# A change to a kernel

A Trainium2 kernel in raw Bass. Each change is traced through the code before it is run; then its result is given, and at the end why.

## The inputs

The reference program's inputs, by name, type and shape:

~~~text
x: float32 [64, 32, 512]
ctx_1024: float32 [64, 257, 512]
mask_Bx1x1xS2_fk0: float32 [64, 1, 1, 257]
L0_xattn_Wq: float32 [512, 512]
L0_xattn_bq: float32 [512]
L0_xattn_Wk: float32 [512, 512]
L0_xattn_bk: float32 [512]
L0_xattn_Wv: float32 [512, 512]
L0_xattn_bv: float32 [512]
L0_xattn_Wo: float32 [512, 512]
L0_xattn_bo: float32 [512]
L0_attn_in_proj_w: float32 [512, 2048]
L0_attn_conv_w: float32 [1024, 1, 4]
L0_attn_conv_b: float32 [1024]
L0_attn_x_proj_w: float32 [1024, 33]
L0_attn_dt_w: float32 [1024]
L0_attn_dt_b: float32 [1024]
L0_attn_A_log: float32 [1024, 16]
L0_attn_D: float32 [1024]
L0_attn_out_proj_w: float32 [1024, 512]
L0_ffn_w1: float32 [2048, 512]
L0_ffn_b1: float32 [2048]
L0_ffn_w2: float32 [512, 2048]
L0_ffn_b2: float32 [512]
~~~

## The kernel

This version passes the check below. Parts that the changes do not touch are left out, as marked.

~~~python
from contextlib import ExitStack
import concourse.bass as bass
import numpy as np
from concourse import mybir
P = 128
ALU = mybir.AluOpType
ACT = mybir.ActivationFunctionType
AX = mybir.AxisListType
F32 = mybir.dt.float32
BF16 = mybir.dt.bfloat16
RMAX = bass.bass_isa.ReduceOp.max
B, S, D = 64, 32, 512
KEYS = 257
H, DEPTH = 16, 32
DI, NS, TAPS = 1024, 16, 4
FF = 2048
DC, IC, FC = D // P, DI // P, FF // P
BT = P // S
NT = B // BT
HC = P // DEPTH
KF = 2 * P
# ... lines 22 to 28 left out
def wait(engine, semaphore, value):
    if isinstance(value, int) and value <= 0:
        return
    engine.wait_ge(semaphore, value)
def perceiver_kernel(nc, x, ctx_kv, mask, Wq, bq, Wk, bk, Wv, bv, Wo, bo, Win, conv_w, conv_b, Wx,
# ... lines 34 to 37 left out
    vlast_dram = nc.dram_tensor("vlast_dram", [B, D], F32, kind="Internal").ap()
    bcd_dram = nc.dram_tensor("bcd_dram", [2 * NS + 1, P], F32, kind="Internal").ap()
    x2_dram = nc.dram_tensor("x2_dram", [NT * P, D], F32, kind="Internal").ap()
    xn3_dram = nc.dram_tensor("xn3_dram", [P, DC, NT * P], F32, kind="Internal").ap()
    sw2_dram = nc.dram_tensor("sw2_dram", [1, D], F32, kind="Internal").ap()
    w1q_dram = nc.dram_tensor("w1q_dram", [FF, D], BF16, kind="Internal").ap()
    w2q_dram = nc.dram_tensor("w2q_dram", [D, FF], BF16, kind="Internal").ap()
    with ExitStack() as ctx:
        def sem(name):
            return ctx.enter_context(nc.semaphore(name))
        bank = [ctx.enter_context(nc.psum_tensor(f"bank{i}", [P, 512], F32)) for i in range(8)]
        def keep(name, shape, dt=F32):
            return ctx.enter_context(nc.sbuf_tensor(name, shape, dt))
        idf = keep("idf", [P, P])
        idb = keep("idb", [P, P], BF16)
        xmax = keep("xmax", [P, 4])
        fs = keep("fs", [P, 8, FC])
# ... lines 55 to 57 left out
        def sb(name, shape, dt=F32):
            taken[0] += -(-4 * int(np.prod(shape[1:])) // 32) * 32
            return first.enter_context(nc.sbuf_tensor(name, shape, dt))
        wq_sb = sb("wq_sb", [P, DC, D])
        wk_sb = sb("wk_sb", [P, DC, D])
        wv_sb = sb("wv_sb", [P, DC, D])
        wo_sb = sb("wo_sb", [P, DC, D])
        win_sb = sb("win_sb", [P, DC, 2 * DI])
        wx_sb = sb("wx_sb", [P, IC, 2 * NS + 1])
        wout_sb = sb("wout_sb", [P, IC, D])
        bo_sb = sb("bo_sb", [P, D])
# ... lines 69 to 71 left out
        A_sb = sb("A_sb", [P, IC, NS])
        consts = sb("consts", [P, 4])
        x1 = sb("x1", [P, D])
# ... lines 75 to 77 left out
        xs = sb("xs", [P, IC, P])
# ... lines 79 to 81 left out
        bcd = sb("bcd", [2 * NS + 1, P])
        before_rows = taken[0]
        BC = sb("BC", [P, 2 * NS + 1, P])
        x2 = sb("x2", [P, D])
        stats = sb("stats", [P, 3, 12])
        ln_out = sb("ln_out", [P, 3, D])
        before_attention = taken[0]
        ctx_sb = sb("ctx_sb", [P, 2, D])
# ... lines 90 to 96 stand in the diff
        Pr = sb("Pr", [P, DC, KEYS])
        PT = sb("PT", [P, 2, DC, P])
        PTl = sb("PTl", [DC, DC, P])
        Qd = sb("Qd", [P, DC, BT, P])
        oT = sb("oT", [P, DC, P])
        soft = sb("soft", [P, 3, DC])
        x_sb = sb("x_sb", [P, D])
        xbo = sb("xbo", [P, D])
        xnT = sb("xnT", [P, DC, P])
        dA = sb("dA", [P, 2, NS * BT, S])
        hb = sb("hb", [P, NS, P])
        xpad = hb[:].rearrange("p n q -> p (n q)")[:, 0:IC * BT * (S + TAPS - 1)].rearrange(
            "p (e s) -> p e s", s=S + TAPS - 1)
# ... lines 110 to 114 left out
        wstage = [staging.enter_context(nc.sbuf_tensor("wstage0", [P, WORDS], F32))]
        staging.enter_context(nc.sbuf_tensor("between", [P, (before_rows - before_mamba) // 4 - WORDS], F32))
        wstage.append(staging.enter_context(nc.sbuf_tensor("wstage1", [P, WORDS], F32)))
        staging.close()
        second = ExitStack()
        def sc(name, shape, dt=F32):
            return second.enter_context(nc.sbuf_tensor(name, shape, dt))
        h_sb = sc("h_sb", [P, FC, NT * P])
        spacer = before_attention + 256 - 4 * FC * NT * P
        sc("spacer", [P, spacer // 4])
        w1qT = sc("w1qT", [P, DC, FF], BF16)
        w2qT = sc("w2qT", [P, FC, D], BF16)
        w1q = sc("w1q", [P, FC, D], BF16)
        second.close()
        third = ExitStack()
        def sd(name, shape, dt=F32):
            return third.enter_context(nc.sbuf_tensor(name, shape, dt))
        sd("below", [P, FC * NT * P + spacer // 4 + FC * D])
        hq = sd("hq", [P, 2, FC, P], BF16)
        xblk = sd("xblk", [P, DC, TB])
        xq = sd("xq", [P, NT * P // TB, DC, TB], BF16)
        fmx = sd("fmx", [P, NT * FC // 4])
        third.close()
        w2q = h_sb[:, 0:2, :].rearrange("p a b -> p (a b)").bitcast(BF16).rearrange("p (j f) -> p j f", f=FF)
        tail = w1qT[:, :, :].rearrange("p a b -> p (a b)").bitcast(F32).rearrange("p (n d) -> p n d", d=D)
        srow, brow = tail[:, 0, :], tail[:, 1, :]
        x2r, orow = tail[:, 2:6, :], tail[:, 6:8, :]
        kv_loaded = sem("kv_loaded")
        early_loaded = sem("early_loaded")
        w_loaded = sem("w_loaded")
        setup_own = sem("setup_own")
# ... lines 146 to 161 left out
        ctxT_copied = sem("ctxT_copied")
        k_psum = sem("k_psum")
        k_copied = sem("k_copied")
        kcol_copied = sem("kcol_copied")
        v_psum = sem("v_psum")
        v_copied = sem("v_copied")
# ... lines 168 to 170 left out
        scored = sem("scored")
# ... lines 172 to 174 left out
        pt_psum = sem("pt_psum")
        pt_copied = sem("pt_copied")
        pt1_copied = sem("pt1_copied")
        o_psum = sem("o_psum")
        o_copied = sem("o_copied")
# ... lines 180 to 200 left out
        bcd_copied = sem("bcd_copied")
# ... lines 202 to 226 left out
        wq_loaded = [sem("w1q_loaded"), sem("w2q_loaded")]
# ... lines 228 to 249 left out
        out_stored = [sem("out_stored0"), sem("out_stored1")]
        block = ctx.enter_context(nc.Block())
        SCANS = [{"p": range(0, 4)},
                 {"a": range(4, 5), "b": range(5, 6), "c": range(6, 9), "d": range(9, 12)},
# ... lines 254 to 267 stand in the diff
            part.q_product(0)
            part.q_spread(0)
            part.scores(0, 0, 0, 0)
            part.scores(0, 0, 0, 1)
            def interval(ta, tm, tail, more):
                for b in range(BT):
                    following = ta is not None and (b < BT - 1 or more)
                    g = ta * BT + b if ta is not None else None
                    last = ta is None
                    start = b == 0 and tm is not None
                    def place(name):
                        if tm is not None:
                            part.decays(tm, DECAYS.get((b, name), ()))
                            part.scans(tm, SCANS[b].get(name, ()))
# ... lines 282 to 287 left out
                    if start:
                        part.mamba_pad(tm)
                        if tail:
                            part.mamba_gated(tm - 1)
                        part.mamba_gate(tm, 0)
                    if b == 0 and ta is not None:
                        part.residual(ta)
                        if more:
                            part.load_x(ta + 1)
                    if ta is not None and b > 0:
                        part.scores(g, ta, b, 0)
                    if start:
                        if last:
                            part.weights_load()
                        if tail:
                            part.mamba_out(tm - 1, ta)
                    elif following:
# ... lines 305 to 307 left out
                    if ta is not None and b > 0:
                        part.scores(g, ta, b, 1)
                    place("a")
                    if ta is not None:
                        part.softmax(g)
                    if start:
# ... lines 314 to 339 stand in the diff
                            part.out_norm(tm - 1)
                        part.mamba_steps(tm)
                        if tail:
                            part.out_rows(tm - 1)
                        part.mamba_keep(tm)
                    if ta is not None:
                        part.weigh_values(g, ta, b)
                    if start:
# ... lines 348 to 358 stand in the diff
                    if ta is not None:
                        if b == BT - 1:
                            part.wo_product(ta, more)
                            if more:
                                part.q_product(ta + 1)
                    place("d")
                    if ta is not None and b == BT - 1:
# ... lines 366 to 370 left out
                        if tm is not None:
                            part.mamba_skip(tm)
                        if more:
# ... lines 374 to 376 left out
                        if more:
# ... lines 378 to 380 left out
                    elif b == BT - 1:
                        part.mamba_skip(tm)
# ... lines 383 to 398 left out
        class Part:
            def load_context(self, g): pass
            def weights_prepare(self, b, name): pass
            def weights_load(self): pass
# ... lines 403 to 409 stand in the diff
            def q_spread(self, t): pass
            def residual(self, t): pass
# ... lines 412 to 418 stand in the diff
            def mamba_norm(self, t): pass
            def mamba_rows(self, t): pass
            def mamba_transpose(self, t): pass
            def mamba_in(self, t): pass
            def mamba_pad(self, t): pass
# ... lines 424 to 430 stand in the diff
            def mamba_skip(self, t): pass
            def decays(self, t, chunks): pass
            def scans(self, t, steps): pass
            def mamba_gated(self, t): pass
            def mamba_out(self, t, ta): pass
            def out_sum(self, t): pass
            def out_norm(self, t): pass
            def out_rows(self, t): pass
            def out_transpose(self, t, now): pass
# ... lines 440 to 443 left out
        def wT_out(n):
            if n < FC:
                return w1qT[:, :, n * P:(n + 1) * P]
            j, q = (n - FC) // 4, (n - FC) % 4
            return w2qT[:, 4 * q:4 * (q + 1), j * P:(j + 1) * P]
        def weight_piece(w, i):
            if i < 2:
                return w[0][FF // 2 * i:FF // 2 * (i + 1), :].rearrange("(i p) d -> p i d", p=P)
            return w[1][D // 2 * (i - 2):D // 2 * (i - 1), :].rearrange("(j p) f -> p j f", p=P)
        def weight_rows(tile, i):
            return tile.rearrange("p (a b) -> p a b", b=D if i < 2 else FF)
# ... lines 455 to 458 left out
        def _(sp):
            with nc.allow_non_contiguous_dma(reason="small vectors, once"):
                sp.dma_start(idf[:], ident_f).then_inc(kv_loaded, 16)
# ... lines 462 to 467 left out
            class Loads(Part):
                def load_context(self, g):
                    wait(sp, ctxT_psum, 2 * g)
                    sp.dma_start(ctx_sb[:], ctx_kv[g, 0:KF, :].rearrange("(h p) d -> p h d", p=P)
                                 ).then_inc(ctx_loaded, 16)
                    wait(sp, mask_scaled, g)
                    sp.dma_start(maskb[:], mask_rows[g].partition_broadcast(P)).then_inc(mask_loaded, 16)
                def scores(self, g, t, b, half):
                    if half:
                        return
                    wait(sp, o_psum, g)
                    sp.dma_start(vlast[:], vlast_dram[bass.ds(g, 1), :].rearrange("o (m k) -> (o m) k", m=DC)
                                 ).then_inc(vlast_loaded, 16)
                def load_x(self, t):
                    wait(sp, xbo_ready, t)
                    wait(sp, ln_done[0], t)
# ... lines 484 to 490 stand in the diff
                    sp.dma_start(bcd_dram, bcd[:]).then_inc(bcd_stored, 16)
                    sp.wait_ge(bcd_stored, 16 * (t + 1))
                    apart(sp)
                    wait(sp, scan_step, 4 * IC * t)
                    sp.dma_start(BC[:, 2 * NS, :], bcd_dram[2 * NS].partition_broadcast(P)).then_inc(dtrow_loaded, 16)
                    sp.dma_start(BC[:, 0:2 * NS, :], bcd_dram[0:2 * NS].partition_broadcast(P)).then_inc(bc_loaded, 16)
# ... lines 497 to 508 left out
                        store_weight_piece(b - 1)
                    if name == "g":
                        store_weight_piece(3)
                def weights_load(self):
                    sp.wait_ge(wo_psum, NT)
                    sp.wait_ge(x1_ready, NT)
                    for i in range(4):
                        sp.wait_ge(wq_stored[i], 16)
                    sp.dma_start(w1q[:], w1q_dram.rearrange("(i p) d -> p i d", p=P)).then_inc(wq_loaded[0], 16)
                    sp.dma_start(w2q, w2q_dram.rearrange("(j p) f -> p j f", p=P)).then_inc(wq_loaded[1], 16)
                    with nc.allow_non_contiguous_dma(reason="small vectors, once"):
                        sp.dma_start(fs[:, 0, :], b1.rearrange("(i p) -> p i", p=P)).then_inc(b1_loaded, 16)
                        sp.dma_start(sw2_dram.rearrange("o (j p) -> p (o j)", p=P), fs[:, 3, 0:DC]
                                     ).then_inc(sw2_stored, 16)
            def load_weight_piece(i):
                wait(sp, w_quantised, 2 * (i - 1))
                sp.dma_start(weight_rows(wstage[i % 2][:], i), weight_piece((w1, w2), i)).then_inc(wf_loaded[i], 16)
            def store_weight_piece(i):
                sp.wait_ge(w_quantised, 2 * (i + 1))
                sp.dma_start(weight_piece((w1q_dram, w2q_dram), i), weight_rows(hb_words, i)).then_inc(wq_stored[i], 16)
            def rest_of_setup():
                sp.dma_start(wq_sb[:], Wq.rearrange("(c p) n -> p c n", p=P)).then_inc(early_loaded, 16)
                sp.dma_start(bo_sb[:], bo.partition_broadcast(P)).then_inc(early_loaded, 16)
                with nc.allow_non_contiguous_dma(reason="small vectors, once"):
# ... lines 533 to 539 left out
                    sp.dma_start(wx_sb[:], Wx.rearrange("(c p) n -> p c n", p=P)).then_inc(w_loaded, 16)
# ... lines 541 to 546 left out
            sp.wait_ge(wT_copied, 2 * FC)
# ... lines 548 to 554 left out
            sp.wait_ge(h_psum, NT * P // TB * FC)
# ... lines 556 to 571 left out
        def _(pe):
            pe.wait_ge(kv_loaded, 16 * KV_DMAS)
            pe.wait_ge(last_rows, 16)
            for c in range(DC):
                last = pe.transpose(bank[0][:, c * B:(c + 1) * B], ln_out[0:B, 0, c * P:(c + 1) * P], idf[0:B, 0:B])
# ... lines 577 to 586 left out
            class Products(Part):
                def kv_transpose(self, g, summed):
                    wait(pe, v_copied, 2 * g)
                    pe.wait_ge(ctx_loaded, 16 * (g + 1))
                    for h in range(2):
                        if h == 1:
                            wait(pe, x2_ready, summed)
                        for c in range(DC):
# ... lines 595 to 601 stand in the diff
                                last = pe.matmul(bank[2 + j][:, (m % 2) * KF:(m % 2 + 1) * KF],
# ... lines 603 to 609 stand in the diff
                                         start=(c == 0), stop=(c == DC - 1))
                    last.then_inc(v_psum, 1)
                def scores(self, g, t, b, half):
                    if b == 0 and not half:
                        pe.wait_ge(qd_ready, HC * (t + 1))
                    for m in (2 * half, 2 * half + 1):
                        pe.wait_ge(k_copied, DC * g + m + 1)
# ... lines 617 to 647 stand in the diff
                    first = isinstance(t, int) and t == 0
# ... lines 649 to 656 stand in the diff
                    if first:
                        for m in range(DC):
                            last = pe.matmul(bank[2][:], bqkv[:, 2, m:m + 1].broadcast_to([P, P]), wo_sb[:, m, :],
                                             start=False, stop=(m == DC - 1))
                    last.then_inc(wo_psum, 1)
                    if first:
                        for m in range(DC):
                            last = pe.matmul(bank[5][:], bqkv[:, 2, m:m + 1].broadcast_to([P, P]), wo_sb[:, m, :],
                                             start=(m == 0), stop=(m == DC - 1))
                        last.then_inc(bvo_psum, 1)
# ... lines 667 to 672 stand in the diff
                        last = pe.transpose(bank[3][:, c * P:(c + 1) * P], ln_out[:, 0, c * P:(c + 1) * P], idf[:])
                    last.then_inc(xnT_psum, 1)
                    pe.wait_ge(xnT_copied, t + 1)
                    for m in range(DC):
                        for c in range(DC):
# ... lines 678 to 680 left out
                def mamba_transpose(self, t):
                    pe.wait_ge(ln_done[1], t + 1)
                    wait(pe, zs_ready, 2 * t)
                    if not (isinstance(t, int) and t < 2):
                        pe.wait_ge(xn3T_copied, t - 1)
                    for c in range(DC):
                        last = pe.transpose(bank[6][:, c * P:(c + 1) * P], ln_out[:, 1, c * P:(c + 1) * P], idf[:])
# ... lines 688 to 693 left out
                                             xn2T[:, c, :], start=(c == 0), stop=(c == DC - 1))
                    last.then_inc(in_psum, 1)
                def mamba_in(self, t):
                    pe.wait_ge(xn2T_copied, t + 1)
                    self.in_product(0)
# ... lines 699 to 711 stand in the diff
                    pe.wait_ge(y_ready, t + 1)
                    pe.wait_ge(v_copied, 2 * (ta * BT + 1) if ta is not None else 2 * B)
                    for c in range(IC):
                        last = pe.matmul(bank[1][:], zs[:, c, :], wout_sb[:, c, :], start=(c == 0), stop=(c == IC - 1))
                    last.then_inc(out_psum, 1)
                def weights_transpose(self, i):
                    pe.wait_ge(wq_loaded[i], 16)
                    if i == 0:
                        pe.wait_ge(x1_ready, NT)
                        pe.wait_ge(bcd_copied, NT)
                    for n in range(FC * i, FC * (i + 1)):
                        if n >= 4:
                            pe.wait_ge(wT_copied, n - 3)
                        for k in range(4):
                            src = (w1q[:, n, k * P:(k + 1) * P] if n < FC
                                   else w2q[:, (n - FC) // 4, (4 * ((n - FC) % 4) + k) * P:(4 * ((n - FC) % 4) + k + 1) * P])
                            last = pe.transpose(bank[2 + n % 4][:, 64 * k:64 * (k + 1)].bitcast(BF16), src, idb[:])
                        last.then_inc(wT_psum, 1)
                def out_transpose(self, t, now):
                    pe.wait_ge(ln_done[2], t + 1)
                    pe.wait_ge(zs_ready, 2 * now + 2)
                    for c in range(DC):
                        last = pe.transpose(bank[6][:, c * P:(c + 1) * P], ln_out[:, 2, c * P:(c + 1) * P], idf[:])
                    last.then_inc(xn3T_psum, 1)
            schedule(Products(), pe)
            with pe.Fori(0, NT * P // TB) as i:
                pe.wait_ge(xq_step, 2 * i + 2)
                for f in range(FC):
                    pe.wait_ge(h_ready, FC * i + f + 1)
# ... lines 741 to 744 left out
            pe.wait_ge(h_ready, 8 + FC * (NT * P // TB))
            with pe.Fori(0, NT // 2) as i:
                for r in range(2):
                    pe.wait_ge(hq_ready, 2 * i + r + 1)
                    pe.wait_ge(row_step, 2 * i + r + 1)
                    for k in range(FC):
                        last = pe.matmul(bank[r][:], hq[:, r, k, :], w2qT[:, k, :], start=(k == 0), stop=(k == FC - 1))
                    last.then_inc(y_psum, 1)
        @block.scalar
        def _(act):
            act.wait_ge(kv_loaded, 16 * KV_DMAS)
            act.wait_ge(setup_pool, 2)
            class Functions(Part):
                def weights_transpose(self, i):
                    act.wait_ge(x1_ready, NT)
                    for n in range(FC * i, FC * (i + 1)):
                        act.wait_ge(wT_psum, n + 1)
# ... lines 762 to 767 stand in the diff
                    wait(act, qk_psum, DC * g)
                    for m in range(DC):
# ... lines 770 to 779 stand in the diff
                        act.activation(A_sb[:], A_sb[:], ACT.Exp).then_inc(setup_act, 1)
                def q_product(self, t):
                    act.wait_ge(xnT_psum, t + 1)
                    wait(act, q_psum, t)
                    act.copy(xnT[:].rearrange("p c q -> p (c q)"), bank[3][:]).then_inc(xnT_copied, 1)
                def softmax(self, g):
                    for m in range(DC):
                        act.wait_ge(scored, DC * g + m + 1)
                        act.activation(Pr[:, m, :], Pr[:, m, :], ACT.Exp, scale=-1.0, bias=soft[:, 0, m:m + 1],
                                       accum_out=soft[:, 1, m:m + 1]).then_inc(exp_done, 1)
                def normalise(self, g):
                    act.wait_ge(recip_done, g + 1)
                    for m in range(DC):
                        act.mul(Pr[:, m, :], Pr[:, m, :], soft[:, 2, m:m + 1]).then_inc(p_ready, 1)
                def weigh_values(self, g, t, b):
                    act.wait_ge(o_psum, g + 1)
                    if b == 0:
                        wait(act, wo_psum, t)
# ... lines 798 to 811 stand in the diff
                    act.wait_ge(xn2T_psum, t + 1)
                    wait(act, in_psum, 4 * t)
                    act.copy(xn2T[:].rearrange("p c q -> p (c q)"), bank[6][:]).then_inc(xn2T_copied, 1)
                def mamba_pad(self, t):
                    wait(act, scan_step, 4 * IC * t)
                    if isinstance(t, int) and t == 0:
                        act.wait_ge(wq_stored[3], 16)
                    for q in range(2):
                        act.wait_ge(in_psum, 4 * t + q + 1)
                        act.copy(xpad[:, 16 * q:16 * (q + 1), TAPS - 1:],
                                 bank[7 - q][:].rearrange("p (e s) -> p e s", s=S)).then_inc(xpad_ready, 1)
                def mamba_conv(self, t):
                    wait(act, y_ready, t)
                    act.wait_ge(xpad_ready, 2 * t + 2)
                    for c in range(IC):
                        act.activation(xs[:, c, :].rearrange("p (b s) -> p b s", s=S),
# ... lines 828 to 834 stand in the diff
                    if i == 0:
                        wait(act, out_psum, t)
                    act.wait_ge(in_psum, 4 * t + i + 3)
                    act.activation(zs[:, 4 * i:4 * (i + 1), :].rearrange("p e q -> p (e q)"), bank[7 - i][:],
                                   ACT.Silu).then_inc(zs_ready, 1)
                    if i == 1:
                        act.activation(consts[:, 1:2], consts[:, 0:1], ACT.Exp).then_inc(passed, 1)
# ... lines 842 to 850 left out
                def mamba_skip(self, t):
                    act.wait_ge(u_ready, 2 * (t + 1))
                    act.wait_ge(bcd_psum, t + 1)
                    for c in range(IC):
                        last = act.mul(xs[:, c, :], xs[:, c, :], chan[:, 3, c:c + 1])
                    last.then_inc(xsD_ready, 1)
                def decays(self, t, chunks):
                    if 0 in chunks:
                        act.wait_ge(dt_step, 10 * t + 10)
                    for c in chunks:
                        wait(act, scan_step, 4 * IC * t + (4 * (c - 2) + 2 if c >= 2 else 0))
                        for n in range(NS):
                            last = act.activation(
                                dA[:, c % 2, n * BT:(n + 1) * BT, 1:],
                                dt[:, c, :].rearrange("p (b s) -> p b s", s=S)[:, :, 1:],
                                ACT.Exp, scale=A_sb[:, c, n:n + 1])
                        last.then_inc(dA_ready, 1)
                def out_transpose(self, t, now):
# ... lines 869 to 871 left out
                    act.copy(xn3T[:].rearrange("p c q -> p (c q)"), bank[6][:]).then_inc(xn3T_copied, 1)
# ... lines 873 to 876 left out
            with act.Fori(0, NT * P // TB) as i:
                for f in range(FC):
                    act.wait_ge(h_psum, FC * i + f + 1)
                    act.activation(h_sb[:, f, bass.ds(i * TB, TB)], bank[f % 8][:], ACT.Relu,
                                   scale=fs[:, 5, f:f + 1], bias=fs[:, 7, f:f + 1]).then_inc(h_ready, 1)
            act.wait_ge(f_scaled, 2)
            act.wait_ge(h_ready, 8 + FC * (NT * P // TB))
            with act.Fori(0, NT // 2) as i:
                for r in range(2):
                    blk = h_sb[:, :, tile_rows(2 * i + r)]
                    act.activation(blk, blk, ACT.Identity, scale=fg[:, 6:7], bias=fg[:, 7:8]).then_inc(hr_step, 1)
        @block.gpsimd
        def _(pool):
# ... lines 890 to 898 left out
            class Side(Part):
                def kv_keys(self, g, t):
                    wait(pool, qk_psum, DC * g)
                    wait(pool, scored, DC * g)
                    pool.wait_ge(setup, 2)
                    pool.tensor_copy(KT[:, :, KF:KEYS], klastT[:, :, bass.ds(g, 1)]).then_inc(kcol_copied, 1)
                    pool.wait_ge(mask_loaded, 16 * (g + 1))
                    apart(pool)
                    pool.tensor_scalar(maskn[:], maskb[:], -NEG, 1.0, ALU.mult, ALU.mult).then_inc(mask_scaled, 1)
                def ln_q(self, t):
                    rstd(0, t)
                def residual(self, t):
# ... lines 911 to 915 left out
                    wait(pool, x1_ready, t)
# ... lines 917 to 919 left out
                def mamba_pad(self, t):
                    wait(pool, scan_step, 4 * IC * t)
# ... lines 922 to 928 left out
                def mamba_keep(self, t):
                    wait(pool, x2_stored, 16 * t)
                    wait(pool, ln_done[2], t)
# ... lines 932 to 945 left out
        def _(dve):
# ... lines 947 to 956 left out
            def layernorm_statistics(i, t, rows):
                dve.bn_stats(stats[:, i, 0:6], rows).then_inc(ln_stat[i], 1)
# ... lines 959 to 961 left out
            def layernorm_rows(i, t, rows, used, count):
                dve.wait_ge(ln_stat[i], 2 * t + 2)
                dve.wait_ge(ln_rstd[i], 2 * (t + 1))
                wait(dve, used, count)
                dve.tensor_scalar(ln_out[:, i, :], rows, stats[:, i, 6:7], stats[:, i, 9:10],
                                  ALU.subtract, ALU.mult).then_inc(ln_done[i], 1)
            def layernorm(i, t, rows, used, count):
                layernorm_statistics(i, t, rows)
                layernorm_rows(i, t, rows, used, count)
# ... lines 971 to 975 left out
            class Elementwise(Part):
# ... lines 977 to 987 left out
                def weights_max(self, i):
                    row, n = (1, FC // 2) if i < 2 else (3, DC // 2)
# ... lines 990 to 993 left out
                def weights_scale(self, i):
                    row, n = (1, FC // 2) if i < 2 else (3, DC // 2)
# ... lines 996 to 999 left out
                    rows = weight_rows(wstage[i % 2][:], i)
                    for k in range(n):
                        at = n * (i % 2) + k
                        dve.tensor_scalar(rows[:, k, :], rows[:, k, :], fs[:, row + 1, at:at + 1], ROUND,
                                          ALU.mult, ALU.add).then_inc(w_scaled, 1)
                def weights_round(self, i, half):
                    if half == 0:
                        dve.wait_ge(w_scaled, (FC // 2, FC, FC + DC // 2, FC + DC)[i])
                        if i > 0:
                            dve.wait_ge(wq_stored[i - 1], 16)
                        else:
                            dve.wait_ge(last_psum, 1)
                    part = slice(WORDS // 2 * half, WORDS // 2 * (half + 1))
                    dve.tensor_scalar(hb_words[:, part], wstage[i % 2][:, part], ROUND, 127.0,
# ... lines 1014 to 1019 stand in the diff
                def ln_q(self, t):
                    dve.wait_ge(x_loaded, 16 * (t + 1))
                    layernorm(0, t, x_sb[:], xnT_psum, t)
                    if isinstance(t, int) and t == 0:
# ... lines 1024 to 1030 left out
                def q_spread(self, t):
                    dve.wait_ge(q_psum, t + 1)
                    wait(dve, qk_psum, DC * BT * t)
                    for j in range(HC):
                        rows = slice(j * DEPTH, (j + 1) * DEPTH)
                        dve.tensor_tensor(
                            Qd[rows, :, :, j * S:(j + 1) * S],
                            bank[4][rows, :].rearrange("p (m b q) -> p m b q", m=DC, b=BT),
                            bqkv[rows, 0, :].unsqueeze(2).unsqueeze(3).broadcast_to([DEPTH, DC, BT, S]),
                            ALU.add).then_inc(qd_ready, 1)
                def scores(self, g, t, b, half):
                    if not half:
                        wait(dve, pt_psum, 3 * g)
                        dve.wait_ge(mask_scaled, g + 1)
                        apart(dve)
                    for m in (2 * half, 2 * half + 1):
                        dve.wait_ge(qk_psum, DC * g + m + 1)
                        apart(dve)
                        dve.tensor_tensor_reduce(Pr[:, m, :], bank[4 + m % 2][:, 0:KEYS], maskn[:], 1.0, HIGHEST,
                                                 ALU.add, ALU.min, soft[:, 0, m:m + 1]).then_inc(scored, 1)
# ... lines 1051 to 1059 stand in the diff
                    wait(dve, x1_kept, t)
                    dve.tensor_tensor(x1[:], bank[2][:], xbo[:], ALU.add).then_inc(x1_ready, 1)
                    if isinstance(t, int) and t == 0:
                        dve.wait_ge(bvo_psum, 1)
                        dve.wait_ge(xbo_ready, 1)
# ... lines 1065 to 1073 left out
                def mamba_conv(self, t):
                    dve.wait_ge(xpad_zeroed, t + 1)
                    for half in range(2):
                        for k in range(1, TAPS):
                            for c in range(4 * half, 4 * half + 4):
                                acc = xs[:, c, :].rearrange("p (b s) -> p b s", s=S)
                                src = xpad[:, c * BT:(c + 1) * BT, TAPS - 1 - k:TAPS - 1 - k + S]
                                tap = convw[:, c, TAPS - 1 - k:TAPS - k]
                                if k == 1:
                                    dve.wait_ge(tap_done, IC * t + c + 1)
# ... lines 1084 to 1093 stand in the diff
                    for c in range(IC):
                        dve.tensor_scalar(dt[:, c, :], BC[:, 2 * NS, :], chan[:, 1, c:c + 1], chan[:, 2, c:c + 1],
                                          ALU.mult, ALU.add).then_inc(dt_step, 1)
                def mamba_dt(self, t):
                    for i, half in enumerate((slice(0, IC // 2), slice(IC // 2, IC))):
# ... lines 1099 to 1101 left out
                    for i, half in enumerate((slice(0, IC // 2), slice(IC // 2, IC))):
                        dve.wait_ge(dt_step, 10 * t + 9 + i)
                        dve.wait_ge(xs_ready, t + 1)
                        dve.tensor_tensor(u[:, half, :], dt[:, half, :], xs[:, half, :], ALU.mult).then_inc(u_ready, 1)
                def scans(self, t, steps):
                    flat = hb[:].rearrange("p n q -> p (n q)")
                    for k in steps:
# ... lines 1109 to 1114 left out
                        if k % 4 == 0:
                            ins = dve.tensor_tensor(hb[:], u[:, c, :].unsqueeze(1).broadcast_to([P, NS, P]),
                                                    BC[:, 0:NS, :], ALU.mult)
                        elif k % 4 == 1:
# ... lines 1119 to 1121 left out
                        elif k % 4 == 2:
                            ins = dve.tensor_tensor(hb[:], hb[:], BC[:, NS:2 * NS, :], ALU.mult)
                        else:
                            n = NS // 2
# ... lines 1126 to 1134 left out
                def mamba_gated(self, t):
                    dve.wait_ge(scan_step, 4 * IC * (t + 1))
                    dve.wait_ge(xsD_ready, t + 1)
                    dve.tensor_tensor(u[:], u[:], xs[:], ALU.add).then_inc(y_step, 1)
# ... lines 1139 to 1171 left out
            def block_maxima(i):
                for f in range(FC):
                    dve.wait_ge(h_ready, 8 + FC * i + f + 1)
                    dve.tensor_reduce(fmx[:, bass.ds(FC * i + f, 1)], h_sb[:, f, bass.ds(i * TB, TB)], AX.X,
# ... lines 1176 to 1181 left out
            dve.wait_ge(h_maxed, FC * (NT * P // TB))
# ... lines 1183 to 1189 left out
            def quantise_rows(j, r):
                dve.wait_ge(hr_step, j + 1)
                dve.tensor_scalar(hq[:, r], h_sb[:, :, tile_rows(j)], ROUND, None, ALU.subtract
                                  ).then_inc(hq_ready, 1)
            def result_rows(j, q, stored):
                r = q % 2
                dve.wait_ge(y_psum, j + 1)
                wait(dve, out_stored[r], stored)
# ... lines 1198 to 1224 left out
_INS = ["x", "ctx_1024", "mask_Bx1x1xS2_fk0"] + ["L0_xattn_" + n for n in (
    "Wq", "bq", "Wk", "bk", "Wv", "bv", "Wo", "bo")] + ["L0_attn_" + n for n in (
        "in_proj_w", "conv_w", "conv_b", "x_proj_w", "dt_w", "dt_b", "A_log", "D", "out_proj_w")] + [
            "L0_ffn_" + n for n in ("w1", "b1", "w2", "b2")]
def kernel(**inputs):
# ... lines 1230 to 1241 left out
    args.append(nc.dram_tensor("out_0_dram", (B, S, D), _mybir.dt.float32, kind="ExternalOutput").ap())
# ... lines 1243 to 1245 left out
~~~

## The check

Each version is built for the chip and then run in the instruction-level simulator with its race detector on. The run must end, and the outputs must be finite and agree with the reference within bounds. A version can fail by a data race, a semaphore race, a deadlock, NaN or inf, wrong values, a read of memory that it has not written, or a refusal by the build. The simulator fills memory that was never written with NaN and refuses most reads of bytes that still belong to an earlier tile.

## Change 1, to the kernel above

~~~diff
--- before.py
+++ after.py
@@ -90,7 +90,7 @@
         ctxT = sb("ctxT", [P, DC, KF])
         klastT = sb("klastT", [P, DC, B])
         KT = sb("KT", [P, DC, KEYS + 1])
-        V = sb("V", [P, 2, 2, D])
+        V = sb("V", [P, 2, D])
         vlast = sb("vlast", [DC, P])
         maskb = sb("maskb", [P, KEYS])
         maskn = sb("maskn", [P, KEYS])
@@ -254,14 +254,14 @@
                  {"a": range(12, 13), "b": range(13, 14), "c": range(14, 16), "d": range(16, 19)},
                  {"a": range(19, 20), "b": range(20, 21), "c": range(21, 23), "d": range(23, 27),
                   "e": range(27, 28), "f": range(28, 31), "g": range(31, 32)}]
-        DECAYS = {(0, "o"): (0,), (0, "q"): (1,), (1, "b"): (2,), (1, "c"): (3,), (2, "b"): (4,),
-                  (2, "c"): (5,), (3, "b"): (6,), (3, "d"): (7,)}
+        DECAYS = {(0, "o"): (0,), (0, "q"): (1,), (1, "c"): (2,), (1, "q"): (3,), (2, "c"): (4,),
+                  (2, "q"): (5,), (3, "c"): (6,), (3, "d"): (7,)}
         def schedule(part, engine):
             part.load_context(0)
             part.kv_transpose(0, 0)
             part.load_context(1)
-            part.kv_values(0, 0, 0)
-            part.kv_values(0, 0, 1)
+            part.kv_values(0, 0)
+            part.kv_values(0, 1)
             part.kv_keys(0, 0)
             part.load_x(0)
             part.ln_q(0)
@@ -314,26 +314,27 @@
                         part.mamba_conv(tm)
                     if b == 0 and more:
                         part.ln_q(ta + 1)
+                    if ta is not None:
+                        part.normalise(g)
                     if start:
                         if tail:
                             part.out_sum(tm - 1)
-                        part.mamba_bcd(tm, ta)
-                        part.mamba_silu(tm, 0)
                         if following:
                             part.kv_transpose(g + 1, ta - 1)
                             if not isinstance(g, int) or g + 2 < B:
                                 part.load_context(g + 2)
+                        part.mamba_bcd(tm)
+                        part.mamba_silu(tm, 0)
+                    if following:
+                        part.kv_keys(g + 1, ta if b == 0 else 0)
                     place("b")
-                    if following and not start:
-                        part.kv_values(g + 1, (b + 1) % 2, 0)
                     if ta is not None:
-                        part.normalise(g)
-                        part.transpose_p(g, ta if b == 0 else 0)
+                        part.transpose_p(g, following)
                     if start:
                         part.mamba_gate(tm, 1)
                         part.mamba_silu(tm, 1)
-                    elif following:
-                        part.kv_values(g + 1, (b + 1) % 2, 1)
+                    if following and not start:
+                        part.kv_values(g + 1, 0)
                     place("c")
                     if start:
                         if tail:
@@ -348,11 +349,10 @@
                         part.mamba_dt(tm)
                         place("o")
                     if start and following:
-                        part.kv_values(g + 1, (b + 1) % 2, 0)
-                        part.kv_values(g + 1, (b + 1) % 2, 1)
+                        part.kv_values(g + 1, 0)
                     place("p")
                     if following:
-                        part.kv_keys(g + 1, ta if b == 0 else 0)
+                        part.kv_values(g + 1, 1)
                     place("q")
                     if start and tail:
                         part.out_transpose(tm - 1, tm)
@@ -403,7 +403,7 @@
             def weights_transpose(self, i): pass
             def kv_transpose(self, g, summed): pass
             def kv_keys(self, g, t): pass
-            def kv_values(self, g, r, h): pass
+            def kv_values(self, g, h): pass
             def load_x(self, t): pass
             def ln_q(self, t): pass
             def q_product(self, t): pass
@@ -412,7 +412,7 @@
             def scores(self, g, t, b, half): pass
             def softmax(self, g): pass
             def normalise(self, g): pass
-            def transpose_p(self, g, t): pass
+            def transpose_p(self, g, following): pass
             def weigh_values(self, g, t, b): pass
             def wo_product(self, t, more): pass
             def x1_write(self, t): pass
@@ -424,7 +424,7 @@
             def mamba_conv(self, t): pass
             def mamba_gate(self, t, i): pass
             def mamba_silu(self, t, i): pass
-            def mamba_bcd(self, t, ta): pass
+            def mamba_bcd(self, t): pass
             def mamba_keep(self, t): pass
             def mamba_steps(self, t): pass
             def mamba_dt(self, t): pass
@@ -484,7 +484,7 @@
                     sp.dma_start(x_sb[:], x_rows[tile_rows(t), :]).then_inc(x_loaded, 16)
                     if isinstance(t, int) and t == 0:
                         rest_of_setup()
-                def mamba_bcd(self, t, ta):
+                def mamba_bcd(self, t):
                     wait(sp, bc_loaded, 16 * t)
                     wait(sp, dtrow_loaded, 16 * t)
                     sp.wait_ge(bcd_copied, t + 1)
@@ -595,7 +595,9 @@
                             last = pe.transpose(bank[h][:, c * P:(c + 1) * P], ctx_sb[:, h, c * P:(c + 1) * P], idf[:])
                         last.then_inc(ctxT_psum, 1)
                 def kv_keys(self, g, t):
+                    pe.wait_ge(ctxT_copied, 2 * (g + 1))
                     wait(pe, x1_ready, t)
+                    wait(pe, o_copied, HC * (g - 1))
                     for j in range(2):
                         for m in (2 * j, 2 * j + 1):
                             for c in range(DC):
@@ -603,7 +605,7 @@
                                                  wk_sb[:, c, m * P:(m + 1) * P], ctxT[:, c, :],
                                                  start=(c == 0), stop=(c == DC - 1))
                         last.then_inc(k_psum, 1)
-                def kv_values(self, g, r, h):
+                def kv_values(self, g, h):
                     pe.wait_ge(ctxT_copied, 2 * (g + 1))
                     for c in range(DC):
                         last = pe.matmul(bank[h][:], ctxT[:, c, h * P:(h + 1) * P], wv_sb[:, c, :],
@@ -617,31 +619,30 @@
                         if m == 0:
                             pe.wait_ge(kcol_copied, g + 1)
                         if m == 1:
-                            wait(pe, o_copied, HC * g)
                             if isinstance(t, int) and t == 1 and b == 0:
                                 pe.wait_ge(bo_ready, 1)
                         if m >= 2:
                             pe.wait_ge(scored, DC * g + m - 1)
                         pe.matmul(bank[4 + m % 2][:, 0:KEYS], Qd[:, m, b, :], KT[:, m, 0:KEYS],
                                   start=True, stop=True).then_inc(qk_psum, 1)
-                def transpose_p(self, g, t):
-                    wait(pe, bcd_copied, t)
+                def transpose_p(self, g, following):
+                    pe.wait_ge(scored, DC * (g + 1))
                     for h in range(2):
                         for m in range(DC):
                             pe.wait_ge(p_ready, DC * g + m + 1)
-                            last = pe.transpose(bank[2 + h][:, m * P:(m + 1) * P], Pr[:, m, h * P:(h + 1) * P], idf[:])
+                            last = pe.transpose(bank[4 + h][:, m * P:(m + 1) * P], Pr[:, m, h * P:(h + 1) * P], idf[:])
                         last.then_inc(pt_psum, 1)
-                    pe.transpose(bank[4][0:DC, 0:P], Pr[:, :, KF], idf[:]).then_inc(pt_psum, 1)
+                    pe.wait_ge(k_copied, DC * (g + 2) if following else DC * (g + 1))
+                    pe.transpose(bank[3][0:DC, 0:P], Pr[:, :, KF], idf[:]).then_inc(pt_psum, 1)
                 def weigh_values(self, g, t, b):
-                    r = b % 2
                     pe.wait_ge(v_copied, 2 * (g + 1))
                     pe.wait_ge(pt_copied, g + 1)
                     pe.wait_ge(pt1_copied, (DC + 1) * (g + 1))
                     pe.wait_ge(vlast_loaded, 16 * (g + 1))
-                    pe.matmul(bank[5][:], vlast[:], PTl[:].rearrange("k m q -> k (m q)"), start=True, stop=False)
+                    pe.matmul(bank[2][:], vlast[:], PTl[:].rearrange("k m q -> k (m q)"), start=True, stop=False)
                     for m in range(DC):
                         for h in range(2):
-                            last = pe.matmul(bank[5][:, m * P:(m + 1) * P], V[:, r, h, m * P:(m + 1) * P],
+                            last = pe.matmul(bank[2][:, m * P:(m + 1) * P], V[:, h, m * P:(m + 1) * P],
                                              PT[:, h, m, :], start=False, stop=(m == DC - 1 and h == 1))
                     last.then_inc(o_psum, 1)
                 def wo_product(self, t, more):
@@ -649,8 +650,6 @@
                     if first:
                         pe.wait_ge(w_loaded, 16 * OTHER_DMAS)
                     pe.wait_ge(o_copied, HC * BT * (t + 1))
-                    if more:
-                        pe.wait_ge(k_copied, DC * BT * (t + 1) + DC // 2)
                     for m in range(DC):
                         last = pe.matmul(bank[2][:], oT[:, m, :], wo_sb[:, m, :], start=(m == 0),
                                          stop=(m == DC - 1 and not first))
@@ -667,6 +666,7 @@
                 def q_product(self, t):
                     pe.wait_ge(ln_done[0], t + 1)
                     pe.wait_ge(k_copied, DC * (BT * t + 1))
+                    wait(pe, pt1_copied, (DC + 1) * BT * t)
                     if isinstance(t, int) and t == 0:
                         pe.wait_ge(wq_scaled, 2)
                     for c in range(DC):
@@ -699,13 +699,13 @@
                     self.in_product(1)
                 def mamba_gate(self, t, i):
                     pe.wait_ge(xpad_ready, 2 * t + i + 1)
+                    if i == 1:
+                        pe.wait_ge(bcd_copied, t + 1)
                     self.in_product(2 + i)
-                def mamba_bcd(self, t, ta):
+                def mamba_bcd(self, t):
                     pe.wait_ge(xs_ready, t + 1)
-                    if ta is not None:
-                        pe.wait_ge(scored, DC * (ta * BT + 1))
                     for c in range(IC):
-                        last = pe.matmul(bank[4][0:2 * NS + 1, 0:P], wx_sb[:, c, :], xs[:, c, :],
+                        last = pe.matmul(bank[6][0:2 * NS + 1, 0:P], wx_sb[:, c, :], xs[:, c, :],
                                          start=(c == 0), stop=(c == IC - 1))
                     last.then_inc(bcd_psum, 1)
                 def mamba_out(self, t, ta):
@@ -762,6 +762,7 @@
                         act.copy(wT_out(n), wT_in(n)).then_inc(wT_copied, 1)
                 def kv_transpose(self, g, summed):
                     wait(act, k_psum, 2 * g)
+                    wait(act, v_psum, 2 * g)
                     act.wait_ge(ctxT_psum, 2 * g + 2)
                     act.copy(ctxT[:, :, P:KF], bank[1][:].rearrange("p (c q) -> p c q", q=P)).then_inc(ctxT_copied, 1)
                 def kv_keys(self, g, t):
@@ -770,10 +771,10 @@
                         act.wait_ge(k_psum, 2 * g + m // 2 + 1)
                         act.activation(KT[:, m, 0:KF], bank[2 + m // 2][:, (m % 2) * KF:(m % 2 + 1) * KF],
                                        ACT.Identity, bias=bqkv[:, 1, m:m + 1]).then_inc(k_copied, 1)
-                def kv_values(self, g, r, h):
-                    wait(act, o_psum, g - 1)
+                def kv_values(self, g, h):
+                    wait(act, o_psum, g)
                     act.wait_ge(v_psum, 2 * g + h + 1)
-                    act.copy(V[:, r, h, :], bank[h][:]).then_inc(v_copied, 1)
+                    act.copy(V[:, h, :], bank[h][:]).then_inc(v_copied, 1)
                 def ln_q(self, t):
                     if isinstance(t, int) and t == 0:
                         act.wait_ge(early_loaded, 16 * EARLY_DMAS)
@@ -798,14 +799,14 @@
                     for j in range(HC):
                         rows = slice(j * DEPTH, (j + 1) * DEPTH)
                         act.copy(oT[rows, :, b * S:(b + 1) * S],
-                                 bank[5][rows, :].rearrange("p (m q) -> p m q", m=DC)[:, :, j * S:(j + 1) * S]
+                                 bank[2][rows, :].rearrange("p (m q) -> p m q", m=DC)[:, :, j * S:(j + 1) * S]
                                  ).then_inc(o_copied, 1)
-                def transpose_p(self, g, t):
+                def transpose_p(self, g, following):
                     act.wait_ge(pt_psum, 3 * g + 2)
-                    act.copy(PT[:, 1].rearrange("p m q -> p (m q)"), bank[3][:]).then_inc(pt1_copied, 1)
+                    act.copy(PT[:, 1].rearrange("p m q -> p (m q)"), bank[5][:]).then_inc(pt1_copied, 1)
                     act.wait_ge(pt_psum, 3 * g + 3)
                     for m in range(DC):
-                        act.mul(PTl[:, m, :], bank[4][0:DC, 0:P], idf[0:DC, m:m + 1]).then_inc(pt1_copied, 1)
+                        act.mul(PTl[:, m, :], bank[3][0:DC, 0:P], idf[0:DC, m:m + 1]).then_inc(pt1_copied, 1)
                 def mamba_transpose(self, t):
                     if isinstance(t, int) and t == 0:
                         act.wait_ge(w_loaded, 16 * OTHER_DMAS)
@@ -828,7 +829,7 @@
                                        xpad[:, c * BT:(c + 1) * BT, TAPS - 1:], ACT.Identity,
                                        scale=convw[:, c, TAPS - 1:TAPS], bias=chan[:, 0, c:c + 1]
                                        ).then_inc(tap_done, 1)
-                def mamba_bcd(self, t, ta):
+                def mamba_bcd(self, t):
                     act.wait_ge(conv_done, (TAPS - 1) * IC * (t + 1))
                     act.activation(xs[:], xs[:], ACT.Silu).then_inc(xs_ready, 1)
                 def mamba_silu(self, t, i):
@@ -1014,6 +1015,7 @@
                                       ALU.subtract, ALU.min).then_inc(w_quantised, 1)
                 def kv_transpose(self, g, summed):
                     wait(dve, k_psum, 2 * g)
+                    wait(dve, v_psum, 2 * g)
                     dve.wait_ge(ctxT_psum, 2 * g + 1)
                     dve.tensor_copy(ctxT[:, :, 0:P], bank[0][:].rearrange("p (c q) -> p c q", q=P)
                                     ).then_inc(ctxT_copied, 1)
@@ -1051,9 +1053,9 @@
                 def softmax(self, g):
                     dve.wait_ge(exp_done, DC * (g + 1))
                     dve.reciprocal(soft[:, 2, :], soft[:, 1, :]).then_inc(recip_done, 1)
-                def transpose_p(self, g, t):
+                def transpose_p(self, g, following):
                     dve.wait_ge(pt_psum, 3 * g + 1)
-                    dve.tensor_copy(PT[:, 0].rearrange("p m q -> p (m q)"), bank[2][:]).then_inc(pt_copied, 1)
+                    dve.tensor_copy(PT[:, 0].rearrange("p m q -> p (m q)"), bank[4][:]).then_inc(pt_copied, 1)
                 def x1_write(self, t):
                     dve.wait_ge(wo_psum, t + 1)
                     dve.wait_ge(xbo_ready, t + 1)
@@ -1084,10 +1086,10 @@
                                 else:
                                     dve.wait_ge(conv_done, (TAPS - 1) * (IC * t + 4 * half) + 4 * (k - 2) + c % 4 + 1)
                                 dve.scalar_tensor_tensor(acc, src, tap, acc, ALU.mult, ALU.add).then_inc(conv_done, 1)
-                def mamba_bcd(self, t, ta):
+                def mamba_bcd(self, t):
                     dve.wait_ge(bcd_psum, t + 1)
                     wait(dve, bcd_stored, 16 * t)
-                    dve.tensor_copy(bcd[:], bank[4][0:2 * NS + 1, 0:P]).then_inc(bcd_copied, 1)
+                    dve.tensor_copy(bcd[:], bank[6][0:2 * NS + 1, 0:P]).then_inc(bcd_copied, 1)
                 def mamba_steps(self, t):
                     dve.wait_ge(dtrow_loaded, 16 * (t + 1))
                     wait(dve, dA_ready, IC * t)
~~~

### Trace

1. Hunks in order.
 - V: `[P, 2, 2, D]` becomes `[P, 2, D]`, so 8192 B per partition become 4096 B. Every later `sb` tensor moves down.
 - DECAYS: the places for chunks 2 to 6 move.
 - schedule: kv_keys moves ahead of transpose_p, normalise moves earlier, mamba_bcd moves behind kv_transpose, and kv_values moves around weigh_values.
 - PE: kv_keys gains waits on `ctxT_copied` and `o_copied`. scores loses its `o_copied` wait. transpose_p uses banks 4, 5 and 3 and waits on `scored` and `k_copied`. weigh_values writes bank 2. wo_product loses a `k_copied` wait. q_product gains `pt1_copied`. mamba_gate(1) gains `bcd_copied`. mamba_bcd writes bank 6.
 - ACT and DVE: the matching bank changes, `v_psum` waits before ctxT is rewritten, and `o_psum` at g instead of g-1.

2. Does single-buffered V race? For key block g+1, ACT does `wait(act, o_psum, g)` with argument g+1, so weigh_values(g) has finished reading V. With b > 0, ACT stalls in kv_values(g+1, 0) until weigh_values(g). That product needs pt_copied g+1, pt1_copied 5(g+1), v_copied 2(g+1) and vlast_loaded, all produced by work placed before the stall. For g = 5 it needs v_copied 12, which the copies for g = 5 have supplied. No cycle.

3. Bank 2: K halves 0 and 1, then O, then wo. kv_keys(g+1) waits for o_copied 4g, so O of g-1 has been read. At b = 0 it waits for x1_ready ta, so the previous wo result has been read. transpose_p(g) waits for k_copied 4(g+2), ahead of weigh_values on PE. The last g = 63 has no kv_keys(64), and no printed PE wait names o_copied 252 before weigh_values(63). It does wait for pt1_copied 320, incremented by ACT copies queued behind the o copies of g = 62. The ScalarE queue is strict FIFO, and the code already reads a loop's completion from its last ACT instruction (`last.then_inc(xsD_ready, 1)`). That suspicion closes.

4. Bank 3: the PTl transpose follows k_copied 4(g+2). q_product(t) writes it after pt1_copied 20t, for t = 1 a wait for 20, the count after g = 3. Banks 4 and 5: transpose_p waits for scored 4(g+1). scores(g+1) comes behind weigh_values(g), which waited for both PT copies. The bvo product in bank 5 also comes behind that, and `bo_ready` still stands before m = 1 of tile 1.

5. Bank 6: mamba_bcd waits for xs_ready t+1. ACT increments it after conv_done, which follows both xpad copies, so in_product(1) has been read. Gate 1 then waits for bcd_copied t+1. DVE reaches mamba_bcd behind kv_transpose, whose products PE issued earlier. No cycle.

6. SP now runs load_context(g+2) before mamba_bcd. It needs mask_scaled g+2 from Pool's kv_keys(g+1). That needs scored 4(g+1) and mask_loaded 16(g+2), the latter from the earlier load_context(g+1). Neither depends on the bcd store.

7. DECAYS: chunk 2 at (1,"c") serves step 9 at (1,"d"). Chunk 3 at (1,"q") serves step 13 at (2,"b") and waits for 6 steps. Chunk 4 at (2,"c") serves step 17 at (2,"d"). Chunk 5 at (2,"q") waits for 14 steps, the last being step 13 at (2,"b"). Chunk 6 at (3,"c") serves step 25. All come in time.

8. Does the V shrink disturb the hand-laid overlay? `spacer = before_attention + 256 - 4 * FC * NT * P` is fixed by before_attention = A, which precedes V. So w1qT starts at A+256 (16384 B), w2qT at A+16640 (16384 B), and w1q at A+33024, ending at A+49408.

9. Attention tensors from A, in bytes with the 32 B rounding: ctx_sb 4096, ctxT 4096, klastT 1024, KT 4128, sum 13344. New V 4096 gives 17440. vlast 512, maskb 1056 and maskn 1056 give 20064. Pr 4128 gives 24192, PT 4096 gives 28288, PTl 2048 gives 30336, Qd 8192 gives 38528. oT 2048 gives 40576, soft 64 gives 40640. x_sb, xbo and xnT at 2048 each give 46784. dA therefore starts at A+46784 and runs to A+63168. With the old V it started at A+50880, 1472 B past w1q's end. Now w1q's last 2624 B cover the front of dA: slot 0, its first 20.5 rows of 128 B.

10. Are the two lifetimes apart? `weights_load` runs at b = 0 of the last interval, where ta is None but tm = NT-1 is live. SP waits for wo_psum NT, x1_ready NT and wq_stored, then issues `sp.dma_start(w1q[:], ...)`. Those waits cover oT, xbo and x1. None covers tile 15's use of dA. In the same interval ACT runs decays chunk 0 at "o" into `dA[:, c % 2, ...]`, slot 0, after waits on dt_step and scan_step only. Chunks 2, 4 and 6 reuse the slot, and DVE scans read it. No printed wait of ACT or DVE on wq_loaded orders the load before these writes.

11. PE also reads `w1q[:, n, ...]`, after wq_loaded[0], and the top of w1q (row n = 15 and part of 13 and 14) shares those bytes. The exact place of weights_transpose is in omitted lines. If it stood ahead of the decays, part of the ordering could come from it. The decays write only `1:` along S, so a DMA over column 0 would still spoil the values set up there. Lines 110 to 114 are also omitted, so a layout assertion there cannot be excluded. None is printed.

12. Forecast: the bank and semaphore rewiring appears sound. The fault is the unadjusted overlay, where the last-interval w1q load and tile 15's dA accesses share 2624 B per partition with no wait of ACT or DVE on wq_loaded. A data race should be met first, with wrong values behind it.

Verdict before the run: it fails with a data race (chance of passing: 6 in 100).

### Result

The version read memory that it had not written, or went out of bounds.

~~~text
RuntimeError: Attempt to read data for sbuf tensor dA (id: 53) accessed memory that's potentially conflicting with
  - w1q (line 121, 
~~~

## Trying a fix

Steps 9 and 10 found this: the message's read of `dA` (id 53) meets `w1q` (line 121; the rest is cut). The read shows the overlap beneath the race that was forecast. A repair must return the 4096 B before `vlast`, restoring `xq` and `fmx` against `hb` too.

~~~diff
--- before.py
+++ after.py
@@ -92,4 +92,5 @@
         KT = sb("KT", [P, DC, KEYS + 1])
         V = sb("V", [P, 2, D])
+        sb("v_spacer", [P, 2, D])
         vlast = sb("vlast", [DC, P])
         maskb = sb("maskb", [P, KEYS])
~~~

The spacer adds 4096 B, so `dA` starts at A+50880 again, 1472 B past the end of `w1q`, and every tensor from `vlast` on regains its passing offset. The space total equals that of the passing kernel. V stays single-buffered. The remaining risk is a second fault in the new bank or semaphore order in the last interval, or in the left-out lines; the waits traced for it hold. Chance of passing: 88 in 100.

The patched version passed the check.

The run confirms that the overlap was the only fault the check met; on a chip the patched version was not run. The patch cures it, adds no order, and gives up the 4096 B that halving `V` freed. "must return the 4096 B" is not shown: 2624 B would part `w1q` from `dA`. Whether `xq` and `fmx` need more room before `hb` turns on their lifetimes as well as on `TB`, whose line is left out.

## Why change 1 failed

The deciding rule is the check's: most reads of bytes that still belong to another tile are refused, and this one was. ACT's decays rewrite only columns `1:`, so column 0 of each overlapped row stays with the weights; likely the first scan read of slot 0 stopped there, though the lines of that scan are left out. Before the change the gap of 1472 B protected these lines, not a wait. A chip would be harmed (not run): weight bytes would stand in the decay's first column.

The trace in hindsight. Steps 8 to 11 reached the cause, and their byte sums recount correctly. Step 12 went wrong: "A data race should be met first". It assumed that the order between the DMA and the decays was missing and would be reported before ownership. Step 11 already held the deciding line: decays write `1:` only, so even with every decay after the load, the scan's read would be refused. The DMA is issued at the start of the last interval and chunk 0 is decayed only at "o", so the load plausibly lands first. With the decays also ordered behind the load, a refused read was the stronger forecast.

Step 11 also miscounts slightly: 2624 B of 1024 B rows is all of rows n = 15 and 14 and part of 13. The bank and semaphore findings of steps 2 to 7 agree with the patched version, which keeps those lines and passed.

To carry over. When a tensor that shares memory with a hand-placed overlay changes size or place, recompute both byte ranges and their lifetimes. If both overlap, the layout is at fault. Bytes that the other tensor's writer does not write again before the next read can then make the check refuse that read, whether or not a race is there as well.
